# A change to a kernel

A Trainium2 kernel in raw Bass. Each change is traced through the code before it is run; then its result is given, and at the end why.

## The inputs

From the reference program:

~~~python
kernel_name = 'mk_flamingo_gated_d1_seqx_r4_d8b72b'
~~~

The reference program's inputs, by name, type and shape:

~~~text
x: float32 [8, 512, 256]
ctx_1024: float32 [8, 1024, 256]
g_xattn: float32 [1]
g_ffn: float32 [1]
L0_xattn_cos: float32 [1024, 32]
L0_xattn_sin: float32 [1024, 32]
L0_xattn_ln_lat_g: float32 [256]
L0_xattn_ln_lat_b: float32 [256]
L0_xattn_ln_ctx_g: float32 [256]
L0_xattn_ln_ctx_b: float32 [256]
L0_xattn_Wq: float32 [256, 1024]
L0_xattn_Wkv: float32 [256, 2048]
L0_xattn_Wo: float32 [1024, 256]
L0_xattn_bo: float32 [256]
L0_ffn_router_w: float32 [64, 256]
L0_ffn_correction_bias: float32 [64]
L0_ffn_up_w: float32 [64, 256, 128]
L0_ffn_down_w: float32 [64, 128, 256]
L0_ffn_shared_up_w: float32 [256, 512]
L0_ffn_shared_down_w: float32 [512, 256]
~~~

## The kernel

This version passes the check below. Parts that the changes do not touch are left out, as marked.

~~~python
from contextlib import ExitStack
import concourse.bass as bass
from concourse import mybir
ALU = mybir.AluOpType
ACT = mybir.ActivationFunctionType
F32 = mybir.dt.float32
FR = mybir.dt.float32r
P = 128
B, N, S, D = 8, 512, 1024, 256
H, DH = 16, 64
PAIRS = H // 2
NT = N // P
ST = S // P
C2 = D // P
EPS = 1e-5
CH = 2 * N
# ... lines 17 to 19 left out
def f32(ap):
    return ap.bitcast(F32)
class Persistent:
    def __init__(self, nc, ctx):
        def sb(name, shape, dt=F32):
            return ctx.enter_context(nc.sbuf_tensor(name, shape, dt))
        self.ident = sb("ident", [P, P])
        self.x1 = sb("x1", [P, B * NT, D])
# ... lines 28 to 31 left out
        self.gates = sb("gates", [P, 2])
        self.minus_half = sb("minus_half", [P, NT])
        self.ones = sb("ones", [P, 1])
# ... lines 35 to 40 left out
class Norms:
    LAT_STEPS = 6
    def __init__(self, nc, pers, sem, name):
        self.nc, self.pers = nc, pers
        self.bn_done, self.stats_done = sem(name + "bn_done"), sem(name + "stats_done")
        self.rstd_step, self.rstd_done, self.normed = (sem(name + "rstd_step"), sem(name + "rstd_done"),
                                                       sem(name + "normed"))
    def moments_of(self, dve, sources, first, n_done):
        pers = self.pers
        for t, src in enumerate(sources):
# ... lines 51 to 57 left out
    def normalise(self, dve, sources, places, first, n_done):
        pers = self.pers
        dve.wait_ge(self.rstd_done, n_done + 1)
        for t, (src, dst) in enumerate(zip(sources, places)):
            st = dve.tensor_scalar(dst, src, pers.moments[:, first + t, 0:1],
                                   pers.power[:, 2, first + t:first + t + 1], ALU.subtract, ALU.mult)
        st.then_inc(self.normed, 1)
    def reciprocals(self, pool, tiles, latent, n_done, n_step):
        pers = self.pers
        k = 0
        def do(out, in0, in1, op, last=False):
            nonlocal k
            pool.tensor_tensor(out, in0, in1, op).then_inc(self.rstd_done if last else self.rstd_step, 1)
# ... lines 71 to 79 left out
        do(a, var, eps, ALU.add)
        do(rr, a, minus_half, ALU.pow, not latent)
        if latent:
            do(r, rr, rr, ALU.mult)
            do(r, r, var, ALU.mult)
# ... lines 85 to 91 stand in the diff
        def sem(name):
# ... lines 93 to 104 stand in the diff
            return split[:, pair, part, c], raw[:, c, :, pair]
        block = ctx.enter_context(nc.Block())
        @block.sync
        def _(sp):
            for c in range(C2):
                sp.dma_start(raw[:, c, 0], ins["Wq"][c * P:(c + 1) * P, :].rearrange("p (g m) -> p g m", m=P)
# ... lines 111 to 117 stand in the diff
            for pair in range(PAIRS):
# ... lines 119 to 134 stand in the diff
            loads = sem("small_loads")
            act.dma_start(pers.cos[:], ins["cos"].rearrange("(t p) d -> p t d", p=P)).then_inc(loads, 16)
            act.dma_start(pers.sin[:], ins["sin"].rearrange("(t p) d -> p t d", p=P)).then_inc(loads, 16)
            for k, who in enumerate(("lat", "ctx")):
                for c in range(C2):
                    act.dma_start(pers.gain[:, k, c:c + 1], ins[f"ln_{who}_g"][c * P:(c + 1) * P].unsqueeze(1)
                                  ).then_inc(loads, 16)
                    act.dma_start(pers.shift[:, k, c:c + 1], ins[f"ln_{who}_b"][c * P:(c + 1) * P].unsqueeze(1)
                                  ).then_inc(loads, 16)
            act.dma_start(gates_in[:, 0:1], ins["g_xattn"].partition_broadcast(P)).then_inc(loads, 16)
            act.dma_start(gates_in[:, 1:2], ins["g_ffn"].partition_broadcast(P)).then_inc(loads, 16)
            act.wait_ge(wq_loaded, 16 * 4)
# ... lines 147 to 154 stand in the diff
        def _(pool):
            pool.memset(pers.ident[:], 0.0).then_inc(zeroed, 1)
            pool.memset(pers.minus_half[:], -0.5)
            pool.memset(pers.eps[:], EPS)
            pool.memset(pers.ones[:], 1.0).then_inc(zeroed, 1)
# ... lines 160 to 164 left out
            norms.reciprocals(pool, slice(NT, NT + ST), False, 1, norms.LAT_STEPS)
        @block.vector
        def _(dve):
            for pair in range(PAIRS):
                dve.wait_ge(w_hi, C2 * (pair + 1))
# ... lines 170 to 178 stand in the diff
            norms.moments_of(dve, latents, 0, 0)
            dve.wait_ge(rows_loaded, 16)
# ... lines 181 to 187 stand in the diff
        def sem(name):
            return ctx.enter_context(nc.semaphore(name))
        affine = sb("affine", [P, 2, C2, N])
# ... lines 191 to 241 stand in the diff
            return (g - jj) // 2 * 3 + 2 * jj
        def loop(eng, step, boundary=None, per_iteration=None, prepare=None):
            with eng.Fori(0, B) as b:
                if boundary:
                    boundary(b)
                with eng.Fori(0, PAIRS // 2) as i:
                    for jj in range(2):
# ... lines 249 to 251 left out
                        for c in range(8):
                            step(g, jj, c, True, True)
                            if prepare:
                                prepare(b, i, jj, g, c)
            g = B * PAIRS
            if per_iteration:
# ... lines 258 to 311 stand in the diff
                for u in range(3):
                    if u == 2:
                        pe.wait_ge(aff_act, b * 3 + 1)
                        pe.wait_ge(aff_dve, b * 3 + 1)
                    for c in range(C2):
                        for t in range(NT):
                            mm = pe.transpose(scores[:, u % 2, c * N + t * P:c * N + (t + 1) * P],
                                              x_nat[:, u * NT + t, c * P:(c + 1) * P], pers.ident[:])
# ... lines 320 to 359 stand in the diff
                            mm = pe.matmul(ps_kv[:, 0:2 * P], ctx_t[:, a, cc, c * P:(c + 1) * P],
                                           w[:, jj, bb, cc, 1:3].rearrange("p t m -> p (t m)"),
# ... lines 362 to 413 stand in the diff
            act.wait_ge(init, 2)
            def boundary(b):
                for u in range(3):
                    dst = (lat_t[:, 0], ctx_t[:, 0, :, 0:N], ctx_t[:, 0, :, N:S])[u]
                    k = 0 if u == 0 else 1
                    act.wait_ge(turned, 1 + b * 6 + 2 * u + 1)
                    act.wait_ge(t_lo, 1 + b * 6 + (2 if u == 2 else 0))
                    act.activation(affine[:, u % 2, 0], scores[:, u % 2, 0:N], ACT.Identity,
                                   bias=pers.shift[:, k, 0:1], scale=pers.gain[:, k, 0:1]).then_inc(aff_act, 1)
                    for c, done in enumerate((aff_act, aff_dve)):
# ... lines 424 to 481 stand in the diff
                if c == LAT_SLOT + 1 and jj == 0:
                    norms.reciprocals(pool, slice(0, 1), True, units_before(g, jj), n_step)
                if c == CTX_SLOT + 1:
# ... lines 485 to 494 stand in the diff
                    pool.tensor_tensor(k_rot[:, buf, :, 0:DH // 2], rope_c[:, buf, :, 0:DH // 2],
# ... lines 496 to 520 stand in the diff
                    if c == LAT_SLOT:
                        norms.moments_of(dve, latent, 0, units_before(g, jj))
                    if c == LAT_SLOT + 3:
                        norms.normalise(dve, latent, [x_nat[:, bass.ds(i, 1), :].rearrange("p a n -> p (a n)")], 0,
                                  units_before(g, jj))
                tile = [x_nat[:, bass.ds(NT + i * 2 + jj, 1), :].rearrange("p a n -> p (a n)")]
                if c == CTX_SLOT:
                    dve.wait_ge(x_loaded[jj], (g - jj) // 2 * 16 + 16)
# ... lines 529 to 531 left out
            def boundary(b):
                def shifted(u):
                    k = 0 if u == 0 else 1
                    dve.wait_ge(turned, 1 + b * 6 + 2 * u + 2)
                    dve.wait_ge(t_lo, 1 + b * 6 + (2 if u == 2 else 0))
                    dve.tensor_scalar(affine[:, u % 2, 1], scores[:, u % 2, N:2 * N], pers.gain[:, k, 1:2],
                                      pers.shift[:, k, 1:2], ALU.mult, ALU.add).then_inc(aff_dve, 1)
                def low(u):
                    dst = (lat_t, ctx_t[:, :, :, 0:N], ctx_t[:, :, :, N:S])[u]
                    for c in range(C2):
                        dve.wait_ge(t_hi, b * 6 + 2 * u + c + 1)
                        dve.tensor_tensor(dst[:, 1, c], affine[:, u % 2, c], f32(dst[:, 0, c]), ALU.subtract
                                          ).then_inc(t_lo, 1)
                shifted(0)
                shifted(1)
                low(0)
# ... lines 548 to 609 stand in the diff
TG = 2 * N
GT = TG // P
NE = E_R + E_S
ROUTE_SCALE = 2.5
TAKEN = -3.0e38
def ffn(nc, pers, ins, out, gates_dram):
    groups = B * N // TG
    with ExitStack() as ctx:
        def sb(name, shape, dt=F32):
            return ctx.enter_context(nc.sbuf_tensor(name, shape, dt))
        def sem(name):
            return ctx.enter_context(nc.semaphore(name))
# ... lines 622 to 625 left out
        earlier = sb("earlier", [P, GROUPS_R, GROUPS_R])
# ... lines 627 to 640 left out
        total = sb("total", [P, GT])
# ... lines 642 to 656 left out
        ps_h = ctx.enter_context(nc.psum_tensor("ps_h", [P, 2, N], F32))
        ps_c = ctx.enter_context(nc.psum_tensor("ps_c", [P, 2, N], F32))
        ps_acc = ctx.enter_context(nc.psum_tensor("ps_acc", [P, C2, 2, N], F32))
# ... lines 660 to 692 left out
        def _(sp):
            sp.dma_start(bo[:], ins["bo"].partition_broadcast(P)).then_inc(loaded, 16)
            sp.dma_start(bias[:], ins["correction_bias"].partition_broadcast(P)).then_inc(loaded, 16)
            sp.dma_start(router[:], ins["router_w"]).then_inc(loaded, 16)
            def load_up(x, e, par):
                if e is None:
                    src = ins["shared_up_w"][:, x * P:(x + 1) * P]
                else:
                    src = ins["up_w"][bass.ds(e, 1)].rearrange("a c n -> (a c) n")
                sp.dma_start(up_raw[:, par], src.rearrange("(c p) n -> p c n", p=P)).then_inc(up_loaded[par], 16)
            def load_dn(x, e, par):
                if e is None:
                    src = ins["shared_down_w"][x * P:(x + 1) * P, :]
                else:
                    src = ins["down_w"][bass.ds(e, 1)].rearrange("a k n -> (a k) n")
# ... lines 708 to 788 left out
        def _(pe):
            pe.wait_ge(loaded, 48)
            for c in range(C2):
                mm = pe.transpose(ps_c[:, 0, c * E_R:(c + 1) * E_R], router[:, c * P:(c + 1) * P],
                                  pers.ident[0:E_R, 0:E_R])
            mm.then_inc(turned_w, 1)
            def down(g, base, par, static, n, last):
# ... lines 796 to 799 left out
                for m in range(C2):
                    for k, (wp, gp) in enumerate(((0, g_hi), (0, g_lo), (1, g_hi))):
                        mm = pe.matmul(ps_acc[:, m, n], dn_w[:, par, wp, m * P:(m + 1) * P], gp[:, n],
                                       start=(first and k == 0), stop=(last and k == 2))
                mm.then_inc(s_dn, 1)
            def visit(g, x, e, static):
                par = x % 2 if isinstance(x, int) else (-1 - static) % 2
                base = g * NE + x
                for n in range(2):
# ... lines 809 to 813 left out
                    for c in range(C2):
                        for wp, xp in ((0, 0), (0, 1), (1, 0)):
                            mm = pe.matmul(ps_h[:, n], up_w[:, par, wp, c], x_t[:, xp, c, n * N:(n + 1) * N],
# ... lines 817 to 821 left out
            def turn(n):
                pe.wait_ge(x_normed, n + 1)
                for half in range(2):
                    for c in range(C2):
                        for t in range(GT // 2):
                            mm = pe.transpose((ps_h, ps_c)[half][:, c, t * P:(t + 1) * P],
                                              x_nat[:, half * (GT // 2) + t, c * P:(c + 1) * P], pers.ident[:])
                        mm.then_inc(x_turned, 1)
            def logits(n):
                pe.wait_ge(x_copied, n * 4 + 4)
                for t in range(GT):
                    for c in range(C2):
                        mm = pe.matmul(ps_c[:, 0, t * E_R:(t + 1) * E_R], x_f[:, c, t * P:(t + 1) * P],
                                       router_t[:, c], start=(c == 0), stop=(c == C2 - 1))
                mm.then_inc(logits_done, 1)
            def routed(g):
                pe.wait_ge(gates_done, g + 1)
                for t in range(GT // 2):
                    mm = pe.transpose(ps_c[:, 0, t * P:(t + 1) * P],
# ... lines 841 to 845 left out
            with pe.Fori(0, groups) as g:
# ... lines 847 to 852 left out
                for t in range(GT):
# ... lines 854 to 856 left out
                    for c in range(C2):
                        o = ((t % 2) * C2 + c) * P
                        mm = pe.transpose(bank[:, o:o + P], y_t[:, c, t * P:(t + 1) * P], pers.ident[:])
# ... lines 860 to 931 left out
        def _(dve):
# ... lines 933 to 960 left out
            def statistics(n, part):
                x1g = pers.x1[:, bass.ds(n % groups * GT, GT), :]
                half = slice(part % 2 * (GT // 2), (part % 2 + 1) * (GT // 2))
# ... lines 964 to 986 left out
            def lows(n):
                for half in range(2):
                    for c in range(C2):
                        dve.wait_ge(x_high, n * 4 + 2 * half + c + 1)
                        dve.tensor_tensor(x_t[:, 1, c, half * N:(half + 1) * N], x_f[:, c, half * N:(half + 1) * N],
                                          f32(x_t[:, 0, c, half * N:(half + 1) * N]), ALU.subtract).then_inc(x_low, 1)
            for part in range(TAIL):
                statistics(0, part)
            with dve.Fori(0, groups) as g:
# ... lines 996 to 1048 left out
                for t in range(0, GT, 2):
# ... lines 1050 to 1052 left out
                    dve.tensor_tensor(y_out[:, t:t + 2], ps_acc[:, (t % 4) // 2, t // 4].rearrange(
                        "p (t n) -> p t n", t=2), x1g[:, t:t + 2], ALU.add).then_inc(y_added, 1)
INS = {"x": "x", "ctx_1024": "ctx", "g_xattn": "g_xattn", "g_ffn": "g_ffn", "L0_xattn_cos": "cos", "L0_xattn_sin": "sin",
       "L0_xattn_ln_lat_g": "ln_lat_g", "L0_xattn_ln_lat_b": "ln_lat_b", "L0_xattn_ln_ctx_g": "ln_ctx_g",
       "L0_xattn_ln_ctx_b": "ln_ctx_b", "L0_xattn_Wq": "Wq", "L0_xattn_Wkv": "Wkv", "L0_xattn_Wo": "Wo",
       "L0_xattn_bo": "bo", "L0_ffn_router_w": "router_w", "L0_ffn_correction_bias": "correction_bias",
       "L0_ffn_up_w": "up_w", "L0_ffn_down_w": "down_w", "L0_ffn_shared_up_w": "shared_up_w",
# ... lines 1060 to 1071 stand in the diff
    import concourse.bacc as _bacc
    from concourse.bass_utils import run_bass_kernel_spmd as _run
    nc = _bacc.Bacc("TRN2", target_bir_lowering=False, num_devices=1)
    arrays, ins = {}, {}
    for name, short in INS.items():
        a = _np.ascontiguousarray(inputs[name])
        arrays[f"in_{name}"] = a
        ins[short] = nc.dram_tensor(f"in_{name}", a.shape, mybir.dt.from_np(a.dtype), kind="ExternalInput").ap()
# ... lines 1080 to 1083 left out
~~~

## The check

Each version is built for the chip and then run in the instruction-level simulator with its race detector on. The run must end, and the outputs must be finite and agree with the reference within bounds. A version can fail by a data race, a semaphore race, a deadlock, NaN or inf, wrong values, a read of memory that it has not written, or a refusal by the build. The simulator fills memory that was never written with NaN and refuses most reads of bytes that still belong to an earlier tile.

## Change 1, to the kernel above

~~~diff
--- before.py
+++ after.py
@@ -85,7 +85,7 @@
             do(r, r, eps, ALU.add)
             do(r, r, minus_half, ALU.pow)
             do(rr, r, rr, ALU.mult, True)
-def setup(nc, pers, ins, w_dram, wo_dram):
+def setup(nc, pers, ins, w_dram):
     with ExitStack() as ctx:
         def sb(name, shape, dt=F32):
             return ctx.enter_context(nc.sbuf_tensor(name, shape, dt))
@@ -93,12 +93,9 @@
             return ctx.enter_context(nc.semaphore(name))
         raw = sb("w_raw", [P, C2, 3, PAIRS, P])
         split = sb("w_split", [P, PAIRS, 2, C2, 3, P], FR)
-        wo_raw = sb("wo_raw", [DH, H, D])
-        wo_split = sb("wo_split", [DH, H, 2, D], FR)
         gates_in = sb("gates_in", [P, 2])
-        wq_loaded, wo_loaded, x_loaded = sem("wq_loaded"), sem("wo_loaded"), sem("x_loaded_first")
+        wq_loaded, x_loaded = sem("wq_loaded"), sem("x_loaded_first")
         gates_done, w_hi, lo_done, stored = sem("tanh_of_gates"), sem("w_hi"), sem("lo_done"), sem("stored")
-        wo_hi_done, wo_lo_done, wo_stored = sem("wo_hi_done"), sem("wo_lo_done"), sem("wo_stored")
         zeroed, selected = sem("zeroed"), sem("selected")
         norms, rows_loaded = Norms(nc, pers, sem, "first_"), sem("rows_loaded")
         def parts(part, pair, c):
@@ -111,7 +108,6 @@
                              ).then_inc(wq_loaded, 16)
                 sp.dma_start(raw[:, c, 1:3], ins["Wkv"][c * P:(c + 1) * P, :].rearrange(
                     "p (t g m) -> p t g m", t=2, m=P)).then_inc(wq_loaded, 16)
-            sp.dma_start(wo_raw[:], ins["Wo"].rearrange("(h d) n -> d h n", d=DH)).then_inc(wo_loaded, 16)
             sp.dma_start(pers.x1[:, 0:NT, :], ins["x"][0].rearrange("(t p) c -> p t c", p=P)).then_inc(x_loaded, 16)
             sp.dma_start(pers.x_nat[:, NT:NT + ST], ins["ctx"][0].rearrange("(t p) c -> p t c", p=P)
                          ).then_inc(rows_loaded, 16)
@@ -119,16 +115,7 @@
                 sp.wait_ge(lo_done, pair + 1)
                 sp.dma_start(w_dram[pair], f32(split[:, pair]).rearrange("p a c t m -> p (a c t m)")
                              ).then_inc(stored, 16)
-            sp.wait_ge(wo_lo_done, 1)
-            for hh in range(2):
-                last = PAIRS - 1 - hh
-                heads = f32(wo_split[:]).rearrange("d (j h) k n -> d j h k n", h=2)[:, :, hh]
-                sp.dma_start(wo_dram[hh + 1:PAIRS, :, hh].rearrange("j d k n -> d j k n"), heads[:, 0:last]
-                             ).then_inc(wo_stored, 16)
-                sp.dma_start(wo_dram[0:hh + 1, :, hh].rearrange("j d k n -> d j k n"), heads[:, last:PAIRS]
-                             ).then_inc(wo_stored, 16)
             sp.wait_ge(stored, 16 * PAIRS)
-            sp.wait_ge(wo_stored, 16 * 4)
             sp.wait_ge(x_loaded, 16)
         @block.scalar
         def _(act):
@@ -147,8 +134,6 @@
             for pair in range(PAIRS):
                 for c in range(C2):
                     act.activation(*parts(0, pair, c), ACT.Copy).then_inc(w_hi, 1)
-            act.wait_ge(wo_loaded, 16)
-            act.activation(wo_split[:, :, 0], wo_raw[:], ACT.Copy).then_inc(wo_hi_done, 1)
             act.wait_ge(loads, 16 * 12)
             act.activation(pers.gates[:], gates_in[:], ACT.Tanh).then_inc(gates_done, 1)
         @block.gpsimd
@@ -170,9 +155,6 @@
                 for c in range(C2):
                     last = dve.tensor_tensor(*parts(1, pair, c), f32(parts(0, pair, c)[0]), ALU.subtract)
                 last.then_inc(lo_done, 1)
-            dve.wait_ge(wo_hi_done, 1)
-            dve.tensor_tensor(wo_split[:, :, 1], wo_raw[:], f32(wo_split[:, :, 0]), ALU.subtract
-                              ).then_inc(wo_lo_done, 1)
             latents = [pers.x1[:, t] for t in range(NT)]
             places = [pers.x_nat[:, t] for t in range(NT + ST)]
             dve.wait_ge(x_loaded, 16)
@@ -181,7 +163,7 @@
             norms.moments_of(dve, places[NT:], NT, 1)
             norms.normalise(dve, latents, places[:NT], 0, 0)
             norms.normalise(dve, places[NT:], places[NT:], NT, 1)
-def attention(nc, pers, ins, w_dram, wo_dram):
+def attention(nc, pers, ins, w_dram):
     with ExitStack() as ctx:
         def sb(name, shape, dt=F32):
             return ctx.enter_context(nc.sbuf_tensor(name, shape, dt))
@@ -191,51 +173,45 @@
         ctx_t = sb("ctx_t", [P, 2, C2, S], FR)
         lat_t = sb("lat_t", [P, 2, C2, N], FR)
         w = sb("w", [P, 2, 2, C2, 3, P], FR)
+        wo = sb("wo", [P, 2, D])
         q_s = sb("q_s", [P, 2, N], FR)
-        wo = sb("wo", [P, 2, 2, D], FR)
+        q_t = sb("q_t", [P, 2, 2, 2, N], FR)
         k_t = sb("k_t", [P, 2, 2, S], FR)
-        v = sb("v", [P, 2, ST, 2, P], FR)
-        q_t = sb("q_t", [P, 2, 2, 2, N], FR)
+        v = sb("v", [P, 2, ST, P])
         rope_c = sb("rope_c", [P, 2, 2, DH])
         rope_s = sb("rope_s", [P, 2, 2, DH])
         k_rot = sb("k_rot", [P, 2, 2, DH])
         k_nat = sb("k_nat", [P, 2, 2, P], FR)
         e = sb("e", [P, 4, CH])
-        e_hi = sb("e_hi", [P, 4, CH], FR)
-        e_lo = sb("e_lo", [P, 2, CH], FR)
-        e_sum = sb("e_sum", [P, CH])
-        e_fold = sb("e_fold", [P, 2, N])
-        o_hi = sb("o_hi", [P, 2, N], FR)
-        o_lo = sb("o_lo", [P, N], FR)
+        e_sum = sb("e_sum", [P, 2, CH])
+        ones = sb("ones_dh", [P, DH])
+        o_raw = sb("o_raw", [P, N])
+        r_den = sb("r_den", [P, N])
+        o_n = sb("o_n", [P, N])
         x_nat = pers.x_nat
-        r_den = sb("r_den", [P, 2, NT])
-        r_gate = sb("r_gate", [P, 2, NT])
         scores = ctx.enter_context(nc.psum_tensor("scores", [P, 2, CH], F32))
         ps_o = ctx.enter_context(nc.psum_tensor("ps_o", [P, N], F32))
         ps_kv = ctx.enter_context(nc.psum_tensor("ps_kv", [P, N], F32))
         ps_kt = ctx.enter_context(nc.psum_tensor("ps_kt", [P, N], F32))
         ps_y = ctx.enter_context(nc.psum_tensor("ps_y", [P, 2, D], F32))
-        DEN = 256
+        y_flat = ps_y[:].rearrange("p a n -> p (a n)")
         init = sem("init")
         norms = Norms(nc, pers, sem, "next_")
         x1_loaded, x_loaded = sem("x1_loaded"), (sem("x_loaded_even"), sem("x_loaded_odd"))
         turned = sem("turned")
         aff_act, aff_dve, t_hi, t_lo = sem("aff_act"), sem("aff_dve"), sem("t_hi"), sem("t_lo")
-        w_loaded, wo_loaded = (sem("w_loaded_even"), sem("w_loaded_odd")), sem("wo_loaded")
-        s_scores, s_exp, s_clip, s_ehi, s_elo, s_sum = (sem("s_scores"), sem("s_exp"), sem("s_clip"),
-                                                         sem("s_ehi"), sem("s_elo"), sem("s_sum"))
-        s_pv, s_ohi, s_olo = sem("s_pv"), sem("s_ohi"), sem("s_olo")
-        s_kv, s_m0, s_vhi = sem("s_kv"), sem("s_m0"), sem("s_vhi")
-        s_rope, s_rot, s_khi, s_klo, s_kt, s_kte = (sem("s_rope"), sem("s_rot"), sem("s_khi"), sem("s_klo"),
-                                                    sem("s_kt"), sem("s_kte"))
+        w_loaded, wo_loaded = ((sem("w_loaded_even"), sem("w_loaded_odd")),
+                               (sem("wo_loaded_even"), sem("wo_loaded_odd")))
         q_loaded = sem("q_loaded")
-        s_q, s_qhi, s_den, s_y, s_m2 = sem("s_q"), sem("s_qhi"), sem("s_den"), sem("s_y"), sem("s_m2")
-        s_rden, s_gate = sem("s_rden"), sem("s_gate")
-        DEN_HEAD = {2: 1, 6: 0}
-        QUERIES = 0
-        OUT = {2: (1, 0), 4: (1, 1), 6: (0, 0), 7: (0, 1)}
-        USES = sorted(OUT)
-        SUM_FREE = [1, 1, 2, 3]
+        s_scores, s_exp, s_clip, s_sum, s_pv = (sem("s_scores"), sem("s_exp"), sem("s_clip"), sem("s_sum"),
+                                                sem("s_pv"))
+        s_kv, s_v, s_rope, s_rot, s_khi, s_klo, s_kt, s_kte = (
+            sem("s_kv"), sem("s_v"), sem("s_rope"), sem("s_rot"), sem("s_khi"), sem("s_klo"), sem("s_kt"),
+            sem("s_kte"))
+        s_q, s_qhi, s_qlo = sem("s_q"), sem("s_qhi"), sem("s_qlo")
+        s_den, s_rec, s_oraw, s_on, s_out, s_add = sem("s_den"), sem("s_rec"), sem("s_oraw"), sem("s_on"), sem("s_out"), sem("s_add")
+        SUM_READ = [1, 2, 3, 4, 5, 5, 6, 7]
+        OUT = {4: 0, 6: 1}
         LAT_SLOT, CTX_SLOT = 0, 4
         UNITS = NT + ST
         def units_before(g, jj):
@@ -258,54 +234,51 @@
                 per_iteration(None, g, 0, 0)
             for c in range(8):
                 step(g, 0, c, False, True)
-            for c in range(7):
+            for c in range(8):
                 step(g + 1, 1, c, False, False)
         block = ctx.enter_context(nc.Block())
         @block.sync
         def _(sp):
             sp.dma_start(f32(w[:, 0]).rearrange("p a c t m -> p (a c t m)"), w_dram[0]).then_inc(w_loaded[0], 16)
+            sp.dma_start(wo[:, 0], ins["Wo"][0:P, :]).then_inc(wo_loaded[0], 16)
             for b in range(1, B):
                 sp.dma_start(pers.x1[:, b * NT:(b + 1) * NT, :],
                              ins["x"][b].rearrange("(t p) c -> p t c", p=P)).then_inc(x1_loaded, 16)
-            def load_wo(j):
-                src = wo_dram[j] if isinstance(j, int) else wo_dram[bass.ds(j, 1)].rearrange("a d h k n -> (a d) h k n")
-                for half in range(2):
-                    sp.dma_start(f32(wo[half * DH:(half + 1) * DH]), src).then_inc(wo_loaded, 16)
             def per_iteration(b, g, j, jj):
-                if not (isinstance(g, int)):
+                if b is not None:
                     sp.wait_ge(s_kv, 1 + g * 8)
                     sp.dma_start(f32(w[:, 1 - jj]).rearrange("p a c t m -> p (a c t m)"),
                                  w_dram[bass.ds((j + 1) % PAIRS, 1)].rearrange("a p n -> (a p) n")
                                  ).then_inc(w_loaded[1 - jj], 16)
-                sp.wait_ge(s_y, 1 + g * 4)
-                load_wo(j)
+                sp.wait_ge(s_out, 2 + 2 * g)
+                if b is not None:
+                    src = ins["Wo"][bass.ds((j + PAIRS - 1) % PAIRS * P, P), :]
+                else:
+                    src = ins["Wo"][(PAIRS - 1) * P:PAIRS * P, :]
+                sp.dma_start(wo[:, 1 - jj], src).then_inc(wo_loaded[1 - jj], 16)
                 if b is not None:
                     sp.wait_ge(turned, 1 + b * 6 + 6)
                     sp.dma_start(x_nat[:, bass.ds(NT + j, 1), :].rearrange("p a c -> p (a c)"),
                                  ins["ctx"][bass.ds((b + 1) % B, 1), bass.ds(j * P, P), :].rearrange("a p c -> (a p) c")
                                  ).then_inc(x_loaded[jj], 16)
-                    sp.wait_ge(s_m2, g * 5 + 3)
+                    sp.wait_ge(s_qlo, g + 1)
                     for head in range(2):
                         for half in range(2):
                             sp.dma_start(f32(q_t[half * DH:(half + 1) * DH, jj, head]),
                                          f32(q_s[head * DH:(head + 1) * DH])).then_inc(q_loaded, 16)
             loop(sp, lambda *a: None, per_iteration=per_iteration)
-            g = B * PAIRS + 1
-            sp.wait_ge(s_y, 1 + 4 * g)
-            load_wo(1)
             sp.wait_ge(w_loaded[0], 16 * (B * PAIRS // 2 + 1))
             sp.wait_ge(w_loaded[1], 16 * (B * PAIRS // 2))
-            sp.wait_ge(wo_loaded, 32 * (B * PAIRS + 2))
+            sp.wait_ge(wo_loaded[0], 16 * (B * PAIRS // 2 + 1))
+            sp.wait_ge(wo_loaded[1], 16 * (B * PAIRS // 2 + 1))
             sp.wait_ge(q_loaded, 1 + 64 * B * PAIRS)
             sp.wait_ge(x_loaded[0], 16 * (B * PAIRS // 2))
             sp.wait_ge(x_loaded[1], 16 * (B * PAIRS // 2))
         @block.tensor
         def _(pe):
             pe.wait_ge(init, 2)
-            pe.matmul(ps_kv[:], v[:, 1, 0, 0, :], q_t[:, 1, 0, 0, :], start=True, stop=True)
-            pe.matmul(ps_o[:], v[:, 1, 0, 0, :], q_t[:, 1, 0, 0, :], start=True, stop=False)
-            pe.matmul(ps_y[:].rearrange("p a n -> p (a n)"), v[:, 1, 0, 0, :], q_t[:, 1, 0, 0, :], start=True, stop=True
-                      ).then_inc(s_y, 1)
+            pe.matmul(ps_kv[:], k_t[:, 1, 0, 0:P], q_t[:, 1, 0, 0, :], start=True, stop=True)
+            pe.matmul(ps_o[:], k_t[:, 1, 0, 0:P], q_t[:, 1, 0, 0, :], start=True, stop=False)
             def boundary(b):
                 pe.wait_ge(norms.normed, 1 + b * UNITS)
                 pe.wait_ge(s_exp, 2 + b * (8 * PAIRS))
@@ -320,40 +293,26 @@
                         mm.then_inc(turned, 1)
             def step(g, jj, c, project, attend):
                 att = 1 - jj
-                q4 = c % 4
-                if c == 0 and project and jj == 0:
-                    pe.wait_ge(aff_act, g // PAIRS * 3 + 3)
-                    pe.wait_ge(aff_dve, g // PAIRS * 3 + 3)
                 if attend:
+                    if c == 0 and project and jj == 0:
+                        pe.wait_ge(aff_act, g // PAIRS * 3 + 3)
+                        pe.wait_ge(aff_dve, g // PAIRS * 3 + 3)
                     pe.wait_ge(s_exp, 1 + g * 8 + c)
                     if c == 0:
                         pe.wait_ge(q_loaded, 1 + g * 64)
                         pe.wait_ge(s_kte, 1 + g * 8)
-                    if c == 3:
+                    if c == 6:
                         pe.wait_ge(s_kte, 1 + g * 8 + 2)
-                    for r in range(2):
-                        s = 2 * q4 + r
+                    for hh in range(2):
                         for part in range(2):
-                            mm = pe.matmul(scores[:, c % 2, r * N:(r + 1) * N],
-                                           k_t[:, att, c // 4, s * P:(s + 1) * P],
-                                           q_t[:, att, c // 4, part, :], start=(part == 0), stop=(part == 1))
+                            mm = pe.matmul(scores[:, c % 2, hh * N:(hh + 1) * N], k_t[:, att, hh, c * P:(c + 1) * P],
+                                           q_t[:, att, hh, part, :], start=(part == 0), stop=(part == 1))
                     mm.then_inc(s_scores, 1)
-                turn = project or (attend and c < 2)
-                if c in DEN_HEAD and (attend or c == 2):
-                    hh = DEN_HEAD[c]
-                    pe.wait_ge(s_kte, 1 + (g * 8 + c if project else B * PAIRS * 8 + 2))
-                    if not project:
-                        pe.wait_ge(s_rden, g * 2 + (0 if c == 2 else 1))
-                    pe.wait_ge(s_sum, g * 8 + (4 if c == 2 else 8))
-                    for t in range(NT):
-                        mm = pe.matmul(ps_kt[:, DEN + t:DEN + t + 1], e_fold[:, hh, t * P:(t + 1) * P],
-                                       pers.ones[:], start=True, stop=True)
-                    mm.then_inc(s_den, 1)
-                if c == 0 and project:
-                    pe.wait_ge(t_lo, 1 + g // PAIRS * 6 + 6)
-                    pe.wait_ge(w_loaded[jj], (g - jj) // 2 * 16 + 16)
                 if project:
-                    pe.wait_ge(s_m0, 1 + g * 8 + c + 1)
+                    if c == 0:
+                        pe.wait_ge(t_lo, 1 + g // PAIRS * 6 + 6)
+                        pe.wait_ge(w_loaded[jj], (g - jj) // 2 * 16 + 16)
+                    pe.wait_ge(s_rope, g * 8 + c + 1)
                     k = 0
                     for cc in range(C2):
                         for a, bb in ((0, 0), (0, 1), (1, 0)):
@@ -362,52 +321,52 @@
                                            start=(k == 0), stop=(k == 5))
                             k += 1
                     mm.then_inc(s_kv, 1)
-                if project and c == QUERIES:
-                    pe.wait_ge(s_m2, g * 5 + 2)
-                    k = 0
-                    for cc in range(C2):
-                        for a, bb in ((0, 0), (0, 1), (1, 0)):
-                            mm = pe.matmul(ps_y[:].rearrange("p a n -> p (a n)"), w[:, jj, bb, cc, 0],
-                                           lat_t[:, a, cc, :], start=(k == 0), stop=(k == 5))
-                            k += 1
-                    mm.then_inc(s_q, 1)
-                if turn:
+                    if c == 0:
+                        pe.wait_ge(s_add, 2 + g * 2)
+                        k = 0
+                        for cc in range(C2):
+                            for a, bb in ((0, 0), (0, 1), (1, 0)):
+                                mm = pe.matmul(y_flat, w[:, jj, bb, cc, 0], lat_t[:, a, cc, :],
+                                               start=(k == 0), stop=(k == 5))
+                                k += 1
+                        mm.then_inc(s_q, 1)
+                if project or (attend and c < 2):
                     pe.wait_ge(s_kte, 1 + g * 8 + c)
-                    if c in DEN_HEAD:
-                        pe.wait_ge(s_rden, g * 2 + (1 if c == 2 else 2))
                     pe.wait_ge(s_klo, g * 8 + c + 1)
                     for hh in range(2):
                         mm = pe.transpose(ps_kt[:, hh * P:(hh + 1) * P], f32(k_nat[:, c % 2, hh]), pers.ident[:])
                     mm.then_inc(s_kt, 1)
-                def project_out(hh, half, use):
-                    pe.wait_ge(s_m2, use)
-                    pe.wait_ge(s_olo, g * 2 + (1 if hh else 2))
-                    pe.wait_ge(wo_loaded, g * 32 + 32)
+                if attend or c < 2:
+                    tile = (c + 6) % 8
+                    buf = att if c >= 2 else 1 - att
+                    pe.wait_ge(s_clip, 1 + g * 8 + c)
+                    if c == 2:
+                        pe.wait_ge(s_oraw, g + 1)
+                    for hh in range(2):
+                        mm = pe.matmul(ps_o[hh * DH:(hh + 1) * DH, :], v[:, buf, tile, hh * DH:(hh + 1) * DH],
+                                       e[:, tile % 4, hh * N:(hh + 1) * N], start=(tile == 0), stop=(tile == 7))
+                    mm.then_inc(s_pv, 1)
+                if c == 1:
+                    if project:
+                        pe.wait_ge(s_qlo, g + 1)
+                    else:
+                        pe.wait_ge(s_add, 2 + g * 2)
+                    pe.wait_ge(s_sum, g * 7 + 4)
+                    for hh in range(2):
+                        mm = pe.matmul(y_flat[hh * DH:(hh + 1) * DH], ones[:], e_sum[:, 1 - jj, hh * N:(hh + 1) * N],
+                                       start=True, stop=True)
+                    mm.then_inc(s_den, 1)
+                if c in OUT:
+                    half = OUT[c]
+                    if half == 0:
+                        pe.wait_ge(s_on, g + 2)
+                        pe.wait_ge(wo_loaded[jj], (g - jj) // 2 * 16 + 16)
+                    else:
+                        pe.wait_ge(s_add, 2 + g * 2 + 1)
                     for i in range(2):
                         t = 2 * half + i
-                        for k, (o_part, wpart) in enumerate(((o_hi[:, hh], 0), (o_hi[:, hh], 1), (o_lo[:], 0))):
-                            mm = pe.matmul(ps_y[:, i, :], o_part[:, t * P:(t + 1) * P], wo[:, hh, wpart, :],
-                                           start=(k == 0), stop=(k == 2))
-                    mm.then_inc(s_y, 1)
-                if attend or c < 2:
-                    x4 = (c + 2) % 4
-                    hh = ((c + 6) % 8) // 4
-                    buf = att if c >= 2 else 1 - att
-                    pe.wait_ge(s_elo, 1 + g * 8 + c)
-                    if c in (2, 6):
-                        pe.wait_ge(s_olo, g * 2 + (1 if c == 2 else 2))
-                    for r in range(2):
-                        s = 2 * x4 + r
-                        for part, e_part in enumerate((e_hi, e_lo)):
-                            place = x4 % (4 if part == 0 else 2)
-                            mm = pe.matmul(ps_o[:], v[:, buf, s, hh, :], e_part[:, place, r * N:(r + 1) * N],
-                                           start=(x4 == 0 and r == 0 and part == 0),
-                                           stop=(x4 == 3 and r == 1 and part == 1))
-                    mm.then_inc(s_pv, 1)
-                if c in OUT and (attend or OUT[c][0] == 1):
-                    hh, half = OUT[c]
-                    before_it = g * 5 + 2 if project else B * PAIRS * 5 + 1 + (0 if attend else 4)
-                    project_out(hh, half, 1 + before_it + USES.index(c))
+                        mm = pe.matmul(ps_y[:, i, :], o_n[:, t * P:(t + 1) * P], wo[:, jj], start=True, stop=True)
+                    mm.then_inc(s_out, 1)
             loop(pe, step, boundary)
         @block.scalar
         def _(act):
@@ -424,58 +383,55 @@
                         act.wait_ge(done, b * 3 + u + 1)
                         act.activation(dst[:, c], affine[:, u % 2, c], ACT.Copy).then_inc(t_hi, 1)
             def step(g, jj, c, project, attend):
-                if c in DEN_HEAD and (attend or c == 2):
-                    hh = DEN_HEAD[c]
-                    act.wait_ge(s_pv, 1 + g * 8 + c + 2)
-                    act.activation(o_hi[:, hh], ps_o[:], ACT.Copy).then_inc(s_ohi, 1)
-                if attend or c == 0:
-                    act.wait_ge(s_clip, 1 + g * 8 + c)
-                    act.wait_ge(s_pv, 1 + g * 8 + c)
-                    act.activation(e_hi[:, (c + 3) % 4], e[:, (c + 3) % 4], ACT.Copy).then_inc(s_ehi, 1)
+                if c == 2:
+                    act.wait_ge(s_pv, 2 + g * 8 + 2)
+                    act.wait_ge(s_on, g + 1)
+                    act.activation(o_raw[:], ps_o[:], ACT.Copy).then_inc(s_oraw, 1)
                 if attend:
                     act.wait_ge(s_scores, g * 8 + c + 1)
-                    act.wait_ge(s_sum, g * 8 + 4 * (c // 4) + SUM_FREE[c % 4])
+                    act.wait_ge(s_pv, 1 + g * 8 + c)
+                    act.wait_ge(s_sum, g * 7 + SUM_READ[c])
                     act.activation(e[:, c % 4], scores[:, c % 2], ACT.Exp, scale=SCALE).then_inc(s_exp, 1)
-                if project and c == QUERIES + 1:
-                    act.wait_ge(s_q, g + 1)
-                    act.activation(q_s[:, 0], ps_y[:].rearrange("p a n -> p (a n)"), ACT.Copy
-                                   ).then_inc(s_qhi, 1)
                 if project or (attend and c == 0):
                     act.wait_ge(s_rot, g * 8 + c + 1)
                     act.activation(k_nat[:, (c + 1) % 2, :, 0:DH], k_rot[:, (c + 1) % 2], ACT.Copy
                                    ).then_inc(s_khi, 1)
                 if project:
                     act.wait_ge(s_kv, 1 + g * 8 + c + 1)
-                    act.activation(v[:, jj, c, :, 0:DH], ps_kv[:, P:2 * P].rearrange("p (h d) -> p h d", h=2),
-                                   ACT.Copy).then_inc(s_vhi, 1)
+                    act.activation(v[:, jj, c], ps_kv[:, P:2 * P], ACT.Copy).then_inc(s_v, 1)
                 if project or (attend and c < 2):
                     buf = jj if c >= 2 else 1 - jj
                     s = (c + 6) % 8
                     act.wait_ge(s_kt, g * 8 + c + 1)
                     act.activation(k_t[:, buf, :, s * P:(s + 1) * P],
                                    ps_kt[:, 0:2 * P].rearrange("p (h n) -> p h n", h=2), ACT.Copy).then_inc(s_kte, 1)
+                if project and c == 0:
+                    act.wait_ge(s_q, g + 1)
+                    act.activation(q_s[:, 0], y_flat, ACT.Copy).then_inc(s_qhi, 1)
             loop(act, step, boundary)
         @block.gpsimd
         def _(pool):
-            pool.sem_inc(s_pv, 2 + 1)
-            pool.sem_inc(s_sum, 2)
-            pool.sem_inc(s_exp, 1 + 1)
-            pool.sem_inc(s_m2, 1)
-            pool.sem_inc(q_loaded, 1)
-            for counted in (s_clip, s_elo, t_lo, turned, norms.normed, s_khi, s_kte, s_m0, s_kv, s_vhi):
+            pool.sem_inc(s_exp, 2)
+            pool.sem_inc(s_clip, 2)
+            pool.sem_inc(s_pv, 2)
+            pool.sem_inc(s_sum, 3)
+            pool.sem_inc(s_add, 2)
+            pool.sem_inc(s_out, 2)
+            pool.sem_inc(s_on, 1)
+            for counted in (q_loaded, t_lo, turned, norms.normed, s_khi, s_kte, s_kv, s_v, s_den):
                 pool.sem_inc(counted, 1)
             def fill(t, value):
                 n = len(t.shape) - 1
                 names = " ".join("abcd"[:n])
                 return pool.memset(t if n == 1 else t.rearrange(f"p {names} -> p ({names})"), value)
-            for t in (k_nat[:, 0], k_nat[:, 1], v[:, 1]):
+            for t in (k_nat[:, 0], k_nat[:, 1]):
                 fill(f32(t), 0.0)
             fill(k_rot[:], 0.0)
-            fill(r_gate[:], 1.0)
             fill(f32(q_t[:, 1]), 0.0)
-            fill(f32(e_hi[:, 2]), 0.0)
-            fill(f32(e_lo[:, 0]), 0.0)
-            fill(e_sum[:], 1.0).then_inc(init, 1)
+            fill(e[:, 2], 0.0)
+            fill(e[:, 3], 0.0)
+            fill(ones[:], 1.0)
+            fill(e_sum[:, 1], 1.0).then_inc(init, 1)
             pool.wait_ge(init, 2)
             def prepare(b, i, jj, g, c):
                 n_step = (g - jj) // 2 * (norms.LAT_STEPS + 2) + jj * (norms.LAT_STEPS + 1)
@@ -485,10 +441,6 @@
                     norms.reciprocals(pool, slice(NT, NT + 1), False, units_before(g, jj) + (1 - jj),
                                       n_step + (1 - jj) * norms.LAT_STEPS)
             def step(g, jj, c, project, attend):
-                if project or (attend and c < 2):
-                    pool.wait_ge(s_khi, 1 + g * 8 + c)
-                    pool.tensor_tensor(k_nat[:, c % 2, :, DH:P], k_rot[:, c % 2], f32(k_nat[:, c % 2, :, 0:DH]),
-                                       ALU.subtract).then_inc(s_klo, 1)
                 if project or (attend and c == 0):
                     buf = (c + 1) % 2
                     pool.wait_ge(s_rope, g * 8 + c + 1)
@@ -496,25 +448,23 @@
                                        rope_s[:, buf, :, DH // 2:DH], ALU.subtract)
                     pool.tensor_tensor(k_rot[:, buf, :, DH // 2:DH], rope_c[:, buf, :, DH // 2:DH],
                                        rope_s[:, buf, :, 0:DH // 2], ALU.add).then_inc(s_rot, 1)
-                q = (c + 3) % 4
-                if q and (attend or c == 0):
-                    head = g * 8 + (0 if c == 0 else 4 if c < 5 else 8)
-                    pool.wait_ge(s_clip, 1 + g * 8 + c)
-                    pool.wait_ge(s_sum, head + q - 1)
-                    pool.tensor_tensor(e_sum[:], e[:, 0] if q == 1 else e_sum[:], e[:, q], ALU.add).then_inc(s_sum, 1)
-                    if q == 3:
-                        pool.wait_ge(s_sum, head + 3)
-                        pool.tensor_tensor(e_fold[:, 0 if c == 4 else 1], e_sum[:, 0:N], e_sum[:, N:2 * N], ALU.add
-                                           ).then_inc(s_sum, 1)
+                if c != 1 and (attend or c == 0):
+                    tile = (c + 7) % 8
+                    total = e_sum[:, 1 - jj if c == 0 else jj]
+                    pool.wait_ge(s_clip, 2 + g * 8 + c)
+                    if c == 2:
+                        pool.wait_ge(s_den, g + 1)
+                    else:
+                        pool.wait_ge(s_sum, g * 7 + (3 if c == 0 else c + 2))
+                    pool.tensor_tensor(total, e[:, 0] if c == 2 else total, e[:, tile % 4], ALU.add).then_inc(s_sum, 1)
             loop(pool, step, prepare=prepare)
         @block.vector
         def _(dve):
             half_cols = DH // 2
             dve.memset(f32(k_t[:, 1]).rearrange("p h n -> p (h n)"), 0.0)
-            dve.memset(f32(v[:, 0, ST // 2:ST]).rearrange("p t h n -> p (t h n)"), 0.0)
-            dve.memset(e[:, 3], 1.0).then_inc(init, 1)
+            dve.memset(v[:, 0, ST - 2:ST].rearrange("p t m -> p (t m)"), 0.0)
+            dve.memset(v[:, 1].rearrange("p t m -> p (t m)"), 0.0).then_inc(init, 1)
             dve.wait_ge(init, 2)
-            dve.wait_ge(x1_loaded, 16 * (B - 1))
             def prepare(b, i, jj, g, c):
                 if jj == 0:
                     latent = [pers.x1[:, bass.ds((b + 1) % B * NT + i, 1), :].rearrange("p a n -> p (a n)")]
@@ -548,62 +498,43 @@
                 shifted(2)
                 low(1)
                 low(2)
+                dve.wait_ge(x1_loaded, 16 * (B - 1))
             def step(g, jj, c, project, attend):
-                def add_out(hh, half, n_y):
-                    dve.wait_ge(s_y, n_y)
-                    for i in range(2):
-                        t = 2 * half + i
-                        row = x1_row(g - 1 if c == 0 else g, hh, t)
-                        last = dve.scalar_tensor_tensor(out=row, in0=ps_y[:, i, :], scalar=r_gate[:, hh, t:t + 1],
-                                                        in1=row, op0=ALU.mult, op1=ALU.add)
-                    last.then_inc(s_m2, 1)
                 if project or (attend and c == 0):
                     buf = (c + 1) % 2
                     tile = (c + 7) % 8
-                    vbuf = jj if c else 1 - jj
-                    dve.wait_ge(s_vhi, 1 + g * 8 + c)
+                    dve.wait_ge(s_v, 1 + g * 8 + c)
                     keys = ps_kv[:, 0:P].rearrange("p (a d) -> p a d", d=half_cols)
                     for table, dst in ((pers.cos, rope_c), (pers.sin, rope_s)):
                         last = dve.tensor_tensor(dst[:, buf].rearrange("p h (k d) -> p (h k) d", k=2), keys,
                                                  table[:, tile].unsqueeze(1).broadcast_to([P, 4, half_cols]), ALU.mult)
                     last.then_inc(s_rope, 1)
-                    dve.tensor_tensor(v[:, vbuf, tile, :, DH:P], ps_kv[:, P:2 * P].rearrange("p (h d) -> p h d", h=2),
-                                      f32(v[:, vbuf, tile, :, 0:DH]), ALU.subtract).then_inc(s_m0, 1)
-                if c == 0:
-                    add_out(0, 1, g * 4 + 1)
-                if c - 1 in OUT and (attend or OUT[c - 1][0] == 1):
-                    hh, half = OUT[c - 1]
-                    dve.wait_ge(s_gate, g * 2 + (1 if hh else 2))
-                    add_out(hh, half, 1 + g * 4 + USES.index(c - 1) + 1)
-                if c in DEN_HEAD and (attend or c == 2):
-                    hh = DEN_HEAD[c]
-                    dve.wait_ge(s_ohi, g * 2 + (1 if c == 2 else 2))
-                    dve.tensor_tensor(o_lo[:], ps_o[:], f32(o_hi[:, hh]), ALU.subtract).then_inc(s_olo, 1)
-                if c in DEN_HEAD and (attend or c == 2):
-                    hh = DEN_HEAD[c]
-                    n = g * 2 + (1 if c == 2 else 2)
-                    dve.wait_ge(s_den, n)
-                    dve.reciprocal(r_den[:, hh], ps_kt[:, DEN:DEN + NT]).then_inc(s_rden, 1)
-                    dve.wait_ge(s_rden, n)
-                    dve.tensor_scalar(r_gate[:, hh], r_den[:, hh], pers.gates[:, 0:1], None, ALU.mult
-                                      ).then_inc(s_gate, 1)
-                if attend or c == 0:
-                    x4 = (c + 3) % 4
-                    dve.wait_ge(s_ehi, g * 8 + c + 1)
-                    dve.wait_ge(s_pv, 3 + g * 8 + c)
-                    dve.tensor_tensor(e_lo[:, x4 % 2], e[:, x4], f32(e_hi[:, x4]), ALU.subtract).then_inc(s_elo, 1)
+                if project or (attend and c < 2):
+                    dve.wait_ge(s_khi, 1 + g * 8 + c)
+                    dve.tensor_tensor(k_nat[:, c % 2, :, DH:P], k_rot[:, c % 2], f32(k_nat[:, c % 2, :, 0:DH]),
+                                      ALU.subtract).then_inc(s_klo, 1)
+                if project and c == 1:
+                    dve.wait_ge(s_qhi, g + 1)
+                    dve.tensor_tensor(q_s[:, 1], y_flat, f32(q_s[:, 0]), ALU.subtract).then_inc(s_qlo, 1)
+                if c in (2, 3):
+                    half = slice((c - 2) * D, (c - 1) * D)
+                    dve.wait_ge(s_den, 1 + g + 1)
+                    dve.reciprocal(r_den[:, half], y_flat[:, half]).then_inc(s_rec, 1)
+                if c == 3:
+                    dve.wait_ge(s_rec, g * 2 + 2)
+                    dve.wait_ge(s_oraw, g + 1)
+                    dve.tensor_tensor(o_n[:], o_raw[:], r_den[:], ALU.mult).then_inc(s_on, 1)
+                if c - 1 in OUT:
+                    half = OUT[c - 1]
+                    dve.wait_ge(s_out, 2 + g * 2 + half + 1)
+                    batch = ((g + 6) // PAIRS + B - 1) % B
+                    rows = (pers.x1[:, batch * NT + 2 * half:batch * NT + 2 * half + 2, :] if isinstance(g, int) else
+                            pers.x1[:, bass.ds(batch * NT + 2 * half, 2), :]).rearrange("p a n -> p (a n)")
+                    dve.scalar_tensor_tensor(out=rows, in0=y_flat, scalar=pers.gates[:, 0:1], in1=rows,
+                                             op0=ALU.mult, op1=ALU.add).then_inc(s_add, 1)
                 if attend:
-                    dve.wait_ge(s_exp, 1 + g * 8 + c + 2)
+                    dve.wait_ge(s_exp, 2 + g * 8 + c + 1)
                     dve.tensor_scalar(e[:, c % 4], e[:, c % 4], EXP_HI, EXP_LO, ALU.min, ALU.max).then_inc(s_clip, 1)
-                if project and c == QUERIES + 1:
-                    dve.wait_ge(s_qhi, g + 1)
-                    dve.tensor_tensor(q_s[:, 1], ps_y[:].rearrange("p a n -> p (a n)"), f32(q_s[:, 0]), ALU.subtract
-                                      ).then_inc(s_m2, 1)
-            def x1_row(g, hh, t):
-                batch = ((g + (7 if hh == 0 else 6)) // PAIRS + B - 1) % B
-                if isinstance(batch, int):
-                    return pers.x1[:, batch * NT + t, :]
-                return pers.x1[:, bass.ds(batch * NT + t, 1), :].rearrange("p a n -> p (a n)")
             loop(dve, step, boundary, prepare=prepare)
 E_R, E_S = 64, 4
 GROUPS_R, PER_G, TOP_G, TOP_K = 8, 8, 4, 8
@@ -1060,12 +991,11 @@
        "L0_ffn_shared_down_w": "shared_down_w"}
 def program(nc, ins, out):
     w_dram = nc.dram_tensor("w_pairs", [PAIRS, P, 2 * C2 * 3 * P], F32, kind="Internal").ap()
-    wo_dram = nc.dram_tensor("wo_heads", [PAIRS, DH, 2, 2, D], F32, kind="Internal").ap()
     gates_dram = nc.dram_tensor("gates_by_expert", [E_R, TG], F32, kind="Internal").ap()
     with ExitStack() as ctx:
         pers = Persistent(nc, ctx)
-        setup(nc, pers, ins, w_dram, wo_dram)
-        attention(nc, pers, ins, w_dram, wo_dram)
+        setup(nc, pers, ins, w_dram)
+        attention(nc, pers, ins, w_dram)
         ffn(nc, pers, ins, out, gates_dram)
 def kernel(**inputs):
     import numpy as _np
~~~

### Trace

1. Diff in order.
- `setup`: drops `wo_raw`, `wo_split`, their semaphores and `wo_dram`.
- Attention buffers: `wo` becomes fp32 `[P,2,D]`, `v` fp32 `[P,2,ST,P]`; `e_hi`, `e_lo`, `e_fold` go; `e_sum` gets two slots; `ones`, `o_raw`, `o_n` and a wide `r_den` come.
- sync: `wo` loaded straight from `Wo` into two slots on two semaphores; q_t DMAs wait on `s_qlo`.
- PE: scores by tile with both heads, PV into two partition halves of `ps_o`, denominator and queries in `y_flat`, output at c = 4 and 6.
- ACT: `o_raw`, one fp32 `v` copy, `q_s` at c = 0.
- Pool: new primes and fills, running sum; k_nat low part moves to DVE.
- DVE: reciprocal, `o_n`, gated add into x1; `x1_loaded` wait moves to the end of `boundary`. `program` follows.

2. Setup. Remaining ACT wait `loads, 16 * 12`: cos, sin, eight gain/shift loads, two gates = 12. `stored` and `x_loaded` waits stay. No name of the removed block is used afterwards. SBUF shrinks in both phases, and so does the semaphore count.

3. Are first reads initialised? PE waits `init` 2, after the Pool fills (`k_nat`, `k_rot`, `q_t[:,1]`, `e[:,2]`, `e[:,3]`, `ones`, `e_sum[:,1]`) and DVE memsets (`k_t[:,1]`, `v[:,0,6:8]`, `v[:,1]`). At g=0, c=0,1 PV reads `v[:,0,6]`, `v[:,0,7]` with `e[:,2]`, `e[:,3]`: zeros. c=2..7 reads `v[:,1,0..5]`: zeros. The first PVs are start=False, on `ps_o` written by the opening full-width start=True matmul. `ps_kv` is written too; DVE's first rope comes after `turned` in `boundary(0)`, behind that matmul. `ps_y` has no opening matmul, but its first access is the start=True query product. Every first read has a writer.

4. Scores and e ring. `s_exp` primed 2, after step (g,c) it is 3+8g+c. PE waits 1+8g+c, that is exp(c-2), owner of `scores[:, c%2]`. `s_pv` primed 2; ACT's wait 1+8g+c is PV(c-2), tile c-4, the old tenant of `e[:, c%4]`. PV waits `s_clip` 1+8g+c: clip primed 2, so clip of tile c-2 is done.

5. Does `SUM_READ` match the Pool? `s_sum` is primed 3, seven increments per g: c=0 gives 4+7g, c=2 gives 5, then 6, 7, 8, 9, 10. exp(c) overwrites tile c-4, summed at Pool step c-3 (tiles 0 and 1 at step 2). Needed: 1, 2, 3, 4, 5, 5, 6, 7. The list is `[1, 2, 3, 4, 5, 5, 6, 7]`. Pool's own waits: c=0 needs 3+7g; c=3..7 need c+2; all agree. At c=2 it rewrites `e_sum[:, jj]`, read by the denominator of g-1; `s_den` is then 1+g, as waited.

6. `y_flat` (one bank, PE/ACT/DVE). Query product waits `s_add` 2+2g, both adds of g-1. ACT copies on `s_q`, DVE subtracts on `s_qhi`, PE denominator waits `s_qlo` g+1. Reciprocals wait `s_den` g+2. Output half 0 waits `s_on` g+2, raised after both reciprocals; half 1 waits `s_add` 2+2g+1, raised by DVE at c=5. Not projecting, the denominator waits `s_add` 2+2g. The bank is handed over at each step, so no collision. The head halves sit in separate quadrants; the Trainium skill's PSUM page has first_mm clear bits only over the quadrants written, so two open groups in `ps_o` keep their bits.

7. `ps_o`, `o_raw`, `o_n`. ACT at c=2 waits `s_pv` 4+8g = PV(1), last tile of pair g-2. PE waits `s_oraw` g+1 before PV(2). `o_raw` reuse waits `s_on` g+1. `o_n` rewrite at DVE c=3 follows DVE's own wait at c=7 of g-1 for `s_out` 2+2g, so PE has read it. The same-engine read of `r_den` has `s_rec` 2g+2.

8. v and keys. ACT rewrites `v[:, jj, c]` after `s_pv` 1+8g+c; its reader PV(g-1,c+2) has count 5+8(g-1)+c = 8g+c-3, passed. `ps_kv`: ACT raises `s_v`, DVE rope waits 1+8g+c and raises `s_rope`, PE waits 8g+c+1. The k_nat low part on DVE waits `s_khi` of step c-1. Could Pool overwrite `k_rot[:, c%2]` at c+1 under that DVE read? Its wait on `s_rope` 8g+c+2 is raised by a DVE instruction later in the queue; the skill calls the VectorE queue strict FIFO. The rope tables are safe: `s_khi` implies `s_rot`. That closes it.

9. Wo slots. Output at g is pair g-2. Load at g goes to `wo[:, 1-jj]`, used at g+1, rows `(j+7)%8` = pair g-1. g=64: slot 0, loaded at g=63 as pair 6. g=65: slot 1, loaded at g=64 as pair 7. The load waits `s_out` 2+2g, outputs of g-1 done. Counts: slot 0 gets 1+32, slot 1 gets 32+1; final waits 16·33 agree, and g=65 waits 33·16.

10. q path. The q_t DMA waits `s_qlo` g+1, which implies PE(g,0), after all score reads of g-1. `q_s` is rewritten on `s_q`, whose PE passed `q_loaded` 1+64g. Closed.

11. Values. `scores` column halves are heads, tile c keys; k_t holds high over low rows and q_t the duplicated q, parts 0 and 1, so the sum is complete. `ones` broadcasts each head's denominator to its 64 rows; `o_n` rows are (head, d), matching Wo rows. Batch: g=2 gives (8//8+7)%8=0; g=65 gives 7. At g=0,1 the numerator is zero over 128 and 1024, so x1 of batch 7 gets plus zero, after the moved `x1_loaded` wait.

12. Epilogue and cycles. g=65: Pool c=0 waits clip 522, count after (64,7) is 2+520=522. PE c=1 waits `s_add` 132 = 2+130; `s_sum` 459 comes from Pool c=0. The range is now 8, so the c=7 add runs. In steady state: DVE(1) needs ACT(0)'s query copy, PE(1) needs DVE(1), DVE(2) needs PE(1), PE(4) needs DVE(3), DVE(5) needs PE(4), PE(6) needs DVE(5), DVE(7) needs PE(6). Every edge goes backwards, no cycle.

13. fp32 `v`/`e` and `o_n`/`wo` matmuls pair equal dtypes, N at most 512, output starts 0 and 64: legal by the column-tile rule. The riskiest access is the shared `y_flat` bank, closed by `s_add`, `s_qlo`, `s_on`. No fault is found; the forecast is a pass, residual risk being in unseen lines and ordering through DVE queue order.

Verdict before the run: it passes the check (chance of passing: 87 in 100).

### Result

The version passed the check. It also gave the right result on a Trainium2 chip.

## Why change 1 passed

A near version failed with a data race:

~~~text
PsumBankConflict: PSUM bank conflict (core 0): PE WRITE(ps_y) and the earlier DVE READ(ps_y) both use PSUM bank 7, partitions 0-31, and nothing orders them: the earlier instruction is DVE instruction #2954 and engine PE is only synchronized with DVE instructions through #2953.
Prior Instruction I-2037 : DVE Reciprocal wait:S[s_den]>=66 out=[dt.float32@r_den_set+256:[[512, 128], [1, 256]]] in=[dt.float32@ps_y_set+256:[[512, 128], [1, 256]]]  update:S[s_rec]++1
[cut]
~~~

From that version to this one:

~~~diff
--- before.py
+++ after.py
@@ -360,5 +360,5 @@
                     half = OUT[c]
                     if half == 0:
-                        pe.wait_ge(s_on, g + 1)
+                        pe.wait_ge(s_on, g + 2)
                         pe.wait_ge(wo_loaded[jj], (g - jj) // 2 * 16 + 16)
                     else:
@@ -386,5 +386,5 @@
                 if c == 2:
                     act.wait_ge(s_pv, 2 + g * 8 + 2)
-                    act.wait_ge(s_on, g)
+                    act.wait_ge(s_on, g + 1)
                     act.activation(o_raw[:], ps_o[:], ACT.Copy).then_inc(s_oraw, 1)
                 if attend:
~~~

The riskiest spot is the shared bank `ps_y`, used in turn for queries, denominators and the output product. Before the first output product at c = 4, both reciprocals must have read it. `pe.wait_ge(s_on, g + 2)` ensures that: `s_on` is primed with 1 and DVE raises it to g+2 at c = 3 of the same g, after the second reciprocal.

The near version waited for `g + 1`, which the previous g already supplies. The message's `S[s_den]>=66` means g = 64, and offset 256 is the second half, read at c = 3. There PE no longer projects, so the `s_rope` wait is gone. While projecting, that wait at c = 4 asks for DVE's rope of c = 4, queued behind the c = 3 work, and covers the low count. At g = 64 the latest DVE work that PE knows is the clip of c = 2, through `s_clip` 1+8g+4. That is likely instruction #2953, with the c = 3 reciprocal #2954 next. PE then writes the bank unordered. The message states the deciding rule. The Trainium skill's PSUM page likewise has a TensorE write and a VectorE access on one bank and quadrant collide. The near version on a chip: not run.

The trace in hindsight. The forecast was right. Step 6 decided it, with "Output half 0 waits `s_on` g+2, raised after both reciprocals", the line the near version lacked. Step 12 is false in "Every edge goes backwards": PE(1) needs DVE(1), the same step, through `s_qlo`. No cycle follows: what stands before DVE's q subtraction in that step, and the subtraction itself, wait only for ACT's work of step 0, and PE issues the step's scores, which DVE's clip needs, before it waits on `s_qlo`. The other counts recheck: `SUM_READ`, the values 522 of `s_clip`, 132 of `s_add` and 459 of `s_sum` (primes included), and 33 loads per `wo` slot. The pass settles, for the simulator, the residual doubt in step 13 about unseen lines and DVE queue order; the chip run shows a right result, not freedom from every race.

To carry over. When a primed semaphore guards a PSUM bank shared by several products, recount the wait for the same iteration's increment, and do it again in the drain iterations, where the projection waits that hid a low count are gone.
